# A change to a kernel

A Trainium2 kernel in raw Bass. Each change is traced through the code before it is run; then its result is given, and at the end why.

## The inputs

From the reference program:

~~~python
kernel_name = 'mk_prb_d4_jaxref_r8_629be7'
~~~

The reference program's inputs, by name, type and shape:

~~~text
L0_attn_x: float32 [4, 256, 512]
L0_attn_wq: float32 [512, 512]
L0_attn_wk: float32 [512, 512]
L0_attn_wv: float32 [512, 512]
L0_attn_wo: float32 [512, 512]
L0_ffn_gate_qweight: int32 [64, 1376]
L0_ffn_gate_scales: float32 [4, 1376]
L0_ffn_gate_qzeros: int32 [4, 172]
L0_ffn_gate_g_idx: int32 [512]
L0_ffn_up_qweight: int32 [64, 1376]
L0_ffn_up_scales: float32 [4, 1376]
L0_ffn_up_qzeros: int32 [4, 172]
L0_ffn_up_g_idx: int32 [512]
L0_ffn_down_qweight: int32 [172, 512]
L0_ffn_down_scales: float32 [10, 512]
L0_ffn_down_qzeros: int32 [10, 64]
L0_ffn_down_g_idx: int32 [1376]
L1_attn_w_qkv: float32 [768, 512]
L1_attn_b_qkv: float32 [768]
L1_attn_w_o: float32 [512, 512]
L1_attn_b_o: float32 [512]
L1_ffn_W_gate: float32 [1376, 512]
L1_ffn_W_up: float32 [1376, 512]
L1_ffn_W_down: float32 [512, 1376]
L2_attn_Wq: float32 [512, 4096]
L2_attn_bq: float32 [4096]
L2_attn_Wk: float32 [512, 4096]
L2_attn_bk: float32 [4096]
L2_attn_Wv: float32 [512, 4096]
L2_attn_bv: float32 [4096]
L2_attn_Wo: float32 [4096, 512]
L2_attn_bo: float32 [512]
L2_attn_gq: float32 [4096]
L2_attn_gk: float32 [4096]
L2_ffn_w1: float32 [1376, 512]
L2_ffn_w3: float32 [1376, 512]
L2_ffn_w2: float32 [512, 1376]
L2_ffn_lora_A1: float32 [16, 512]
L2_ffn_lora_B1: float32 [1376, 16]
L2_ffn_lora_A3: float32 [16, 512]
L2_ffn_lora_B3: float32 [1376, 16]
L2_ffn_lora_A2: float32 [16, 1376]
L2_ffn_lora_B2: float32 [512, 16]
L3_attn_wq_w: float32 [512, 512]
L3_attn_wq_b: float32 [512]
L3_attn_wk_w: float32 [16, 512]
L3_attn_wk_b: float32 [16]
L3_attn_wv_w: float32 [16, 512]
L3_attn_wv_b: float32 [16]
L3_attn_wo_w: float32 [512, 512]
L3_attn_wo_b: float32 [512]
L3_ffn_w1: float32 [1792, 512]
L3_ffn_w1_scale: float32 [14, 4]
L3_ffn_w3: float32 [1792, 512]
L3_ffn_w3_scale: float32 [14, 4]
L3_ffn_w2: float32 [512, 1792]
L3_ffn_w2_scale: float32 [4, 14]
~~~

## The kernel

This version passes the check below. Parts that the changes do not touch are left out, as marked.

~~~python
from contextlib import ExitStack
import numpy as np
import concourse.bass as bass
from concourse import mybir
P = 128
BATCH, SEQ, D = 4, 256, 512
TOK = BATCH * SEQ
HALF = 512
NH = TOK // HALF
KT = D // P
SLOTS = 4
HEADS, HD = 32, 16
# ... lines 13 to 23 left out
H2, HD2 = 32, 128
# ... lines 25 to 54 left out
def constants():
# ... lines 56 to 63 left out
    half = ang[:, np.arange(P) % (HD // 2)].T
# ... lines 65 to 75 left out
        for part in range(4):
# ... lines 77 to 79 left out
    shift = np.zeros((P, 1), np.int32)
# ... lines 81 to 84 left out
        self.sem, self.by = sem, by
        self.count = 1
    def reserve(self, n):
        base = self.count
        self.count += n
        return base
# ... lines 91 to 93 left out
def build(nc, t, out):
    ctx = ExitStack()
    with ctx:
# ... lines 97 to 112 left out
        shift = sb("shift", [P, 1], I32)
# ... lines 114 to 136 left out
        nat = sb("nat", [P, SLOTS, D])
        with ExitStack() as own:
            p_front = own.enter_context(nc.sbuf_tensor("p_front", [P, 2 * SLOTS, 512], F32))
        w_hi = sb("w_hi", [P, SLOTS, D], F32R)
        w_lo = sb("w_lo", [P, SLOTS, D], F32R)
# ... lines 142 to 218 left out
        KH = KT // 2
        rms, ssq, raw2, sq2, rms_rows, ws, ws_hi, mids = arena(
# ... lines 221 to 274 left out
        lo = sig("lo", "dve")
# ... lines 276 to 320 left out
        sq_done = sig("sq_done", "act")
        raw_done = [sig("raw_q_done", "dve"), sig("raw_k_done", "dve")]
# ... lines 323 to 328 left out
        ssq_done = sig("ssq_done", "pool")
# ... lines 330 to 358 left out
        def at(half):
            return slice(half * HALF, (half + 1) * HALF)
# ... lines 361 to 385 left out
        def sp_slot(sp, s, i):
            if s.tw is not None and (s.prev or not (isinstance(i, int) and i < SLOTS)):
                sp.wait_ge(vturned.sem, s.vt0 + before(i, SLOTS) - lag(s, i))
            elif isinstance(i, int) and i < SLOTS or s.mode == "direct":
                sp.wait_ge(lo.sem, s.lo0 + before(i, SLOTS))
# ... lines 391 to 399 left out
        def pe_turn(pe, s, i, j, views):
            pe.wait_ge(loaded[j].sem, loaded_count(s, i, j))
            pe.wait_ge(lo.sem, s.lo0 + before(i, 2))
# ... lines 403 to 411 left out
        def dve_turn(dve, s, i, j, parts):
# ... lines 413 to 416 left out
            dve.wait_ge(lo.sem, s.lo0 + before(i, 2))
# ... lines 418 to 454 left out
        def dve_dequant(dve, s, i, j, parts):
            dve.wait_ge(unpacked.sem, s.un0 + i + 1)
            dve.wait_ge(turned.sem, s.turned0 + i + 1)
            dve.wait_ge(lo.sem, s.lo0 + before(i, 2))
# ... lines 459 to 498 left out
        def dve_lo(dve, s, i, j, parts):
# ... lines 500 to 503 left out
            ins.then_inc(lo.sem, 1)
        def pe_chunk(pe, s, i, j, rows, rhs, to, first=True, last=True, norm=None):
            pe.wait_ge(lo.sem, s.lo0 + i + 1)
# ... lines 507 to 691 left out
        def pool_sum(pool, s, half, k):
# ... lines 693 to 697 left out
            nc.gpsimd.tensor_tensor(s.sum[:, half, :], first, xT[:, k, at(half)], ALU.add).then_inc(ln_sums.sem, 1)
# ... lines 699 to 707 left out
        def act_squares(act, s, half):
            if half:
                act.wait_ge(step_a.sem, ln_turn(s, "var", 0))
            for k in range(KT):
                act.wait_ge(step_b.sem, s.b0 + KT * half + k + 1)
                nc.scalar.activation(s.sq[:, k, :], s.cen[:, k, at(half)], ACT.Square).then_inc(step_c.sem, 1)
        def dve_squares(dve, s, half):
            for k in range(1, KT):
# ... lines 716 to 718 left out
                nc.vector.tensor_tensor(s.sq[:, 0, :], s.sq[:, 0, :], s.sq[:, k, :], ALU.add).then_inc(step_d.sem, 1)
# ... lines 720 to 858 left out
        def sp_up(sp, s, opening=False, pair=None):
            def load(i, j, ft):
# ... lines 861 to 865 left out
                if s.mode == "dequant":
# ... lines 867 to 869 left out
                    v = nat[:, j, :].bitcast(I32).rearrange("p (k c) -> p k c", c=P)
                    for k in range(KT):
                        sp.dma_start(v[:, k, 0:n], each_word(w[k * words:(k + 1) * words, cols])).then_inc(loaded[j].sem, 16)
                else:
                    for dst, src in turn_loads(w[up_cols(s, ft), :], 0, D):
                        sp.dma_start(dst(j), src).then_inc(loaded[j].sem, 16)
            up_rounds(sp, s, load, lambda i, j, ft: None, opening, LEAD_LOAD, pair=pair)
        def pe_up_ahead(pe, s, i, j, ft):
            if s.mode == "dequant":
                pe_spread(pe, s, i, j, [D * (j % 2) + k * P for k in range(KT)], up_cols(s, ft))
# ... lines 880 to 882 left out
        def pe_up_half(pe, s, i, half, ks=range(KT)):
            to = acc[i % 2][half]
            for k in ks:
                r_hi, r_lo = xn(k, half)
                for x, (w, r) in enumerate(((w_hi, r_hi), (w_hi, r_lo), (w_lo, r_hi))):
# ... lines 888 to 891 left out
        def pe_up_half_first(pe, s, i, half):
            to = acc[i % 2][half]
            pe.wait_ge(lo.sem, s.lo0 + i + 1)
            for x, (w, r) in enumerate(((w_hi, xn_hi), (w_lo, xn_hi), (w_hi, xn_lo))):
# ... lines 896 to 903 left out
        def pe_up_first(pe, s):
# ... lines 905 to 910 left out
            pe.wait_ge(lo.sem, s.lo0 + 2)
            pe_up_half(pe, s, 1, 0)
            delta(4)
            pe.wait_ge(lo.sem, s.lo0 + 3)
# ... lines 915 to 918 left out
            pe.wait_ge(lo.sem, s.lo0 + 4)
# ... lines 920 to 1051 left out
        def pool_up_scale(pool, s, i, j, ft):
            if s.scales is not None:
                pool_scale(pool, s, i, j, D, s.scales[:, j % 2, bass.ds(ft, 1), :].rearrange("p o k -> p (o k)"))
# ... lines 1055 to 1097 left out
        def pe_wo_half(pe, s, half, m, ks=range(KT)):
            if 0 in ks:
                if m == 0:
                    pe.wait_ge(ot_lo.sem, s.att.tl + CHUNKS // 2 * (half + 1))
                pe.wait_ge(lo.sem, s.lo0 + m + 1)
                if m >= 2:
                    pe.wait_ge(out_read.sem, wo_evacuated(s, half, m - 2))
            for k in ks:
                r_hi, r_lo = s.rhs(k, half, P)
                for x, (w, r) in enumerate(((w_hi, r_hi), (w_hi, r_lo), (w_lo, r_hi))):
# ... lines 1108 to 1122 left out
        def dve_wo_tile(dve, s, half, m):
            dve.wait_ge((half0, used)[half].sem, (s.half00, s.used0)[half] + m + 1)
            x, a, b = xT[:, m, at(half)], acc[m % 2][half][:, :], s.chunks[m].get("bias")
            if b is None:
                ins = nc.vector.tensor_tensor(x, a, x, ALU.add)
            else:
                ins = nc.vector.scalar_tensor_tensor(x, a, b, x, ALU.add, ALU.add)
# ... lines 1130 to 1228 left out
        def dve_proj(dve, s, opening=False):
# ... lines 1230 to 1237 left out
            def work(i, j, c):
# ... lines 1239 to 1242 left out
                for half in range(NH):
# ... lines 1244 to 1246 left out
                    if c.get("bias") is None:
                        ins = nc.vector.tensor_tensor(x, a, x, ALU.add)
                    else:
                        ins = nc.vector.scalar_tensor_tensor(x, a, c["bias"], x, ALU.add, ALU.add)
# ... lines 1251 to 1265 left out
        def rows_chunk(w, r0, k0=0, **more):
            return dict(loads=turn_loads(w[r0:r0 + P, :], 0, D), parts=ALL, rows=[P] * KT, first=True, last=True, k0=k0,
# ... lines 1268 to 1290 left out
        def packed_down_chunks(w, width):
# ... lines 1292 to 1294 left out
            for m in range(KT):
                for kts in split_kts(nf, -(-nf // 4)):
# ... lines 1297 to 1299 left out
                    for k, kt in enumerate(kts):
                        rows = P if k < n - 1 else last
                        dst = (lambda j, k=k, rows=rows: nat[0:rows, j, k * P:(k + 1) * P].bitcast(I32))
                        loads.append((dst, each_word(w[kt * words:kt * words + rows // PACK, m * P:(m + 1) * P])))
                    found.append(dict(loads=loads, parts=whole(n, last), rows=[P] * (n - 1) + [last],
                                      kts=kts, cols=slice(m * P, (m + 1) * P), first=kts[0] == 0,
# ... lines 1306 to 1309 left out
        def dve_zeros(dve):
            r = slice(0, TABLE_ROWS)
# ... lines 1312 to 1315 left out
        def act_zeros(act):
            r = slice(0, TABLE_ROWS)
# ... lines 1318 to 1322 left out
        def dve_hots(dve):
            r = slice(0, TABLE_ROWS)
# ... lines 1325 to 1328 left out
            nc.vector.tensor_tensor(h, i, n, ALU.add).then_inc(hot_done.sem, 1)
# ... lines 1330 to 1332 left out
            for name, row, groups in TABLES:
                rows, n_in = slice(row, row + 4 * groups), F0 if name == "down" else D
# ... lines 1335 to 1337 left out
        def pool_scale_part(pool):
            r = slice(0, TABLE_ROWS)
            nc.gpsimd.tensor_copy(table[r, 1, :], scale_f[r, :]).then_inc(scale_done.sem, 1)
        def dve_scales(dve, part):
            r = slice(0, TABLE_ROWS)
            dve.wait_ge(scale_done.sem, part + 2)
            nc.vector.scalar_tensor_tensor(scale_f[r, :], table[r, 1, :], table_column((C_PART2, C_PART3)[part]), scale_f[r, :],
                                           ALU.mult, ALU.add).then_inc(scale_cut.sem, 1)
# ... lines 1346 to 1427 left out
        def rope_add(eng, e, s, n):
# ... lines 1429 to 1431 left out
            e.tensor_tensor(v, v, rot, ALU.add).then_inc(step_d.sem, 1)
# ... lines 1433 to 1457 left out
        def act_shift_rows(act, proj):
            s, rows = proj.heads, slice(ROWS, P)
# ... lines 1460 to 1476 left out
        def sp_in0_load(sp, s, i):
# ... lines 1478 to 1480 left out
            sp.dma_start(nat[:, i % SLOTS, :], t[f"L0_attn_w{kind}"][c * P:(c + 1) * P, :]).then_inc(loaded[i % SLOTS].sem, 16)
# ... lines 1482 to 1487 left out
        def pe_in0(pe, s, up):
            norm = s.norm
            def turn(i):
                pe_turn(pe, s, i, i % SLOTS, [nat[:, i % SLOTS, k * P:(k + 1) * P] for k in range(KT)])
# ... lines 1492 to 1498 left out
            BY_K = list(enumerate((k, w, r) for k in range(KT) for w, r in ((w_hi, xn_hi), (w_hi, xn_lo), (w_lo, xn_hi))))
            def piece(n, pairs=BY_K):
                tile, half = PIECES[n]
                if pairs[0][0] == 0:
                    pe.wait_ge(lo.sem, s.lo0 + tile + 1)
# ... lines 1504 to 1507 left out
            def first(n):
                tile, half = PIECES[n]
                pe.wait_ge(lo.sem, s.lo0 + tile + 1)
                order = list(enumerate((k, w, r) for w, r in ((w_hi, xn_hi), (w_lo, xn_hi), (w_hi, xn_lo)) for k in range(KT)))
# ... lines 1512 to 1544 left out
            pe.wait_ge(lo.sem, s.lo0 + s.n)
# ... lines 1546 to 1626 left out
        def dve_add(dve, s, pieces):
            for n in pieces:
# ... lines 1629 to 1631 left out
                nc.vector.tensor_tensor(v, v, rot, ALU.add).then_inc(step_d.sem, 1)
# ... lines 1633 to 1698 left out
        def sp_v0(sp, s):
            for c in range(QC):
                sp_slot(sp, s, c)
                sp.dma_start(nat[:, c, :], t["L0_attn_wv"][c * P:(c + 1) * P, :]).then_inc(loaded[c].sem, 16)
        def pe_v0(pe, s, opening=False):
            def turn(i):
                pe_turn(pe, s, i, i, [nat[:, i, k * P:(k + 1) * P] for k in range(KT)])
# ... lines 1706 to 1710 left out
            pe.wait_ge(lo.sem, s.lo0 + QC)
            for tt in range(s.tiles):
# ... lines 1713 to 1716 left out
                for k in range(KT):
                    for x, (r, w) in enumerate(((xn_hi, w_hi), (xn_lo, w_hi), (xn_hi, w_lo))):
# ... lines 1719 to 1733 left out
        def dve_v0(dve, s, opening=False):
# ... lines 1735 to 1739 left out
            rows = slice(ROWS, P)
# ... lines 1741 to 1750 left out
        STEPS = 6
        ALL_STEPS = STEPS * QC
# ... lines 1753 to 1774 left out
        JSTEPS = JOINT * STEPS
# ... lines 1776 to 1784 left out
        def plan_att(m, split):
            s = Stage()
            n = CHUNKS * STEPS
# ... lines 1788 to 1804 left out
        def sp_stack(sp, s, slot, two, stacks, parts, pair):
            rows = slice(pair * ST, (pair + 1) * ST)
# ... lines 1807 to 1820 left out
        def sp_units(sp, s, units):
# ... lines 1822 to 1824 left out
            for u in units:
# ... lines 1826 to 1829 left out
                if u >= UNIT_SLOTS:
                    sp.wait_ge(shifted.sem, s.sh + 2 * STEPS * (u - UNIT_SLOTS + 1))
# ... lines 1832 to 1835 left out
                for x, part in enumerate((0, 0, 1)):
                    for e in range(2):
                        rows = slice(x * ST + e * HD, x * ST + (e + 1) * HD)
# ... lines 1839 to 1843 left out
        def sp_att(sp, s):
            for b in range(BATCH):
# ... lines 1846 to 1858 left out
                for two in range(QC // 2):
                    c = slice(2 * two, 2 * two + 2)
                    sp_q_split(sp, s, [SPLIT_Q.index((n, b * SEQ // HALF)) for n in range(c.start, c.stop)])
                    qh, ql = (x[:, c, b * SEQ:(b + 1) * SEQ] for x in (s.m.hi, s.m.lo))
# ... lines 1863 to 1878 left out
        def q_parts(s, n):
            c, half = SPLIT_Q[n]
            return st_q[:, c, at(half)], s.m.hi[:, c, at(half)], s.m.lo[:, c, at(half)]
        def act_split(act, s, parts):
            for x in parts:
                if x in range(s.n):
                    q, hi, lo = q_parts(s, x)
# ... lines 1886 to 1890 left out
        def low_split(eng, e, s, n):
            q, hi, lo = q_parts(s, n)
            eng.wait_ge(split_hi.sem, s.hi0 + s.order.index(n) + 1)
            e.tensor_tensor(lo, q, hi.bitcast(F32), ALU.subtract).then_inc(q_split[n // QC].sem, 1)
# ... lines 1895 to 1905 left out
        def inside(i):
            return 0 <= i < CHUNKS
        def pe_att(pe, s):
            def scores(i, part):
                qt, h, nh = step_heads(part)
                n = STEPS * i + part
# ... lines 1912 to 1927 left out
            def tops(i):
                pe.wait_ge(max_done.sem, s.mx + STEPS * (i + 1))
# ... lines 1930 to 1936 left out
            def shift(i, part):
                n = STEPS * i + part
                if n >= 2:
                    pe.wait_ge(exp_done.sem, s.ex + n - 1)
                if part == 0:
                    pe.wait_ge(top_copied.sem, s.tc + i + 1)
                if n == 0:
                    pe.wait_ge(shift_rows.sem, s.neg + 1)
                o = bank[3 + n % 2]
                keys, queries = att_keys(s, i), att_queries(s, i)
                heads = 2 if part < PAIRS else 4
                nc.tensor.matmul(o.rearrange("p (h q) -> p h q", h=heads)[:, :, 0:P], mask16[:, :], bcast(ident16[:, :], heads),
                                 start=True, stop=False, skip_group_check=True)
                if part < PAIRS:
                    for e in range(2):
                        mm = nc.tensor.matmul(o[:, e * SEQ:(e + 1) * SEQ], keys[:, part, e, 0:P], queries[:, part, :],
                                              start=False, stop=e == 1, skip_group_check=True)
                else:
                    for x in range(4):
                        h = 4 * (part - PAIRS) + x
                        mm = nc.tensor.matmul(o[:, x * P:(x + 1) * P], keys[:, h // 2, h % 2, P:SEQ],
                                              queries[:, h // 2, P:SEQ], start=False, stop=x == 3, skip_group_check=True)
                mm.then_inc(shifted.sem, 1)
            def values(i, kb):
                chunk, seq, slot = att_place(s, i)
                pe.wait_ge(exp_done.sem, s.ex + STEPS * i + (STEPS if kb else PAIRS))
# ... lines 1963 to 1965 left out
                for e in range(2):
                    for pair in range(PAIRS):
                        h = 2 * pair + e
                        if kb:
                            p = att_p(s, STEPS * i + PAIRS + h // 4)[:, h % 4 * P:(h % 4 + 1) * P]
                        else:
                            p = att_p(s, STEPS * i + pair)[:, e * SEQ:(e + 1) * SEQ]
# ... lines 1973 to 2017 left out
            def joint():
                n_g = CHUNKS // JOINT
                def score(g, n):
                    if 0 <= g < n_g:
                        scores(JOINT * g + n // STEPS, n % STEPS)
                def turn(g, c):
                    if 0 <= g < n_g:
                        tops(JOINT * g + c)
                def shifts(g, *parts):
                    for n in parts if 0 <= g < n_g else ():
                        joint_shift(g, n)
                def out(g, c):
                    for kb in range(2) if 0 <= g < n_g else ():
# ... lines 2031 to 2036 stand in the diff
                    for n in range(3):
                        score(g + 2, 3 + n)
                        shifts(g + 1, n)
                    shifts(g + 1, 3)
                    score(g + 2, 6)
                    shifts(g + 1, 4)
                    score(g + 2, 7)
                    shifts(g + 1, 5)
                    score(g + 2, 8)
                    turn(g + 2, 0)
                    out(g, 1)
# ... lines 2048 to 2061 stand in the diff
                if inside(i):
                    values(i, 0)
                    values(i, 1)
                for part in range(3):
                    if inside(i + 2):
# ... lines 2067 to 2074 stand in the diff
                n = STEPS * i + part
                dve.wait_ge(s_ready.sem, s.sr + n + 1)
                if part == 0 and i >= 2:
                    dve.wait_ge(top_turned.sem, s.tt + i - 1)
                nc.vector.tensor_reduce(s.m.top[:, i % 2, qt, ROWS + h:ROWS + h + nh],
                                        bank[n % 3][:, :].rearrange("p (h k) -> p h k", h=nh), AX.X, ALU.max)\
                  .then_inc(max_done.sem, 1)
# ... lines 2082 to 2103 left out
            if s.m is heads1:
# ... lines 2105 to 2109 left out
                def joint_tops(g, first, last):
                    for n in range(first, last) if 0 <= g < n_g else ():
                        top(JOINT * g + n // STEPS, n % STEPS)
# ... lines 2113 to 2118 left out
                for g in range(-2, n_g + 1):
# ... lines 2120 to 2140 left out
                    if g == n_g - 2:
                        dve.wait_ge(shifted.sem, s.sh + CHUNKS * 3 // 4 * STEPS)
# ... lines 2143 to 2145 left out
            for part in range(STEPS):
                top(0, part)
            for i in range(-1, CHUNKS + 1):
                for part in range(3) if inside(i + 2) else ():
# ... lines 2150 to 2153 left out
                for x, step in enumerate(norm_steps):
                    if inside(i - 1):
                        step(i - 1)
                    if inside(i + 2) and x < 3:
# ... lines 2158 to 2162 left out
                if i == CHUNKS - 2:
                    dve.wait_ge(shifted.sem, s.sh + CHUNKS * 3 // 4 * STEPS)
# ... lines 2165 to 2174 left out
        def act_att(act, s, wo):
# ... lines 2176 to 2182 left out
            def exps(i, part):
                n = STEPS * i + part
                act.wait_ge(shifted.sem, s.sh + n + 1)
                if n >= RING:
                    was, part_was = divmod(n - RING, STEPS)
# ... lines 2188 to 2235 left out
            for i in range(-1, CHUNKS + 2):
                if inside(i + 1):
                    shift_queries(i + 1)
                if inside(i - 2):
                    high_part(i - 2)
                for part in range(STEPS) if inside(i + 1) else ():
# ... lines 2242 to 2244 left out
        def pool_att(pool, s, adapter=None):
            def low_part(i):
                pool.wait_ge(ot_hi.sem, s.th + i + 1)
                nc.gpsimd.tensor_tensor(att_out(s, s.m.lo, i), s.m.o[:, i % 2, :], att_out(s, s.m.hi, i).bitcast(F32), ALU.subtract)\
# ... lines 2249 to 2256 left out
        PLAIN = SLOTS
        W_ROUNDS = H2 // 2
        def plan_qk2():
            s = plan_chunks(2 * H2, "direct", 1)
            units = H2 - PLAIN // 2
            hi.reserve(PLAIN + 3 * units - 2 * H2)
            lo.reserve(PLAIN + 3 * units - 2 * H2)
# ... lines 2264 to 2270 stand in the diff
            s.pr0, s.p40, s.mid0 = product.reserve(6 * units), product_4.reserve(units), mid.reserve(3 * units)
            return s
        def head(it, p):
            return 2 * it + p
        def unit(it, p):
            return 2 * it + p - PLAIN // 2
# ... lines 2277 to 2280 left out
        def has_before(it, p):
            return not (isinstance(it, int) and unit(it, p) == 0)
        def has_after(it, p):
            return not (isinstance(it, int) and head(it, p) == H2 - 1)
        def unit_rounds(eng, body):
            body(1)
            with eng.Fori(2, W_ROUNDS - 1) as it:
                body(it)
            body(W_ROUNDS - 1)
        def unit_weights(p):
            q, k = nat[:, 2 * p, :], nat[:, 2 * p + 1, :]
            c1, c2 = slice(0, KH * P), slice(KH * P, D)
# ... lines 2293 to 2296 left out
        def sp_qk2(sp, s, opening=False):
            def load(i, j, h):
                w = t["L2_attn_W" + "qk"[j % 2]].rearrange("(k p) n -> p k n", p=P)
                sp.dma_start(nat[:, j, :].rearrange("p (k c) -> p k c", c=P), w[:, :, bass.ds(h * P, P)])\
                  .then_inc(loaded[j].sem, 16)
            def store(j, h):
                sp.wait_ge(raw_done[j % 2].sem, s.raw0[j % 2] + 2 * h + 2)
                sp.dma_start(qk_dram[bass.ds(h, 1), j % 2, :, :].rearrange("o p c -> (o p) c"), raw2[:, j, :])\
# ... lines 2305 to 2310 left out
            for i in range(PLAIN):
                if i + LEAD_LOAD < 2 * PLAIN:
                    sp_slot(sp, s, i + LEAD_LOAD)
                    load(i + LEAD_LOAD, i + LEAD_LOAD - PLAIN, (i + LEAD_LOAD) // 2)
                store(i, i // 2)
            def body(it):
                for p in range(2):
                    if not (isinstance(it, int) and it == W_ROUNDS - 1):
                        sp.wait_ge(lo.sem, s.lo0 + PLAIN + 3 * unit(it, p) + 3)
# ... lines 2320 to 2326 left out
            store(SLOTS - 1, H2 - 1)
# ... lines 2328 to 2330 left out
        def pe_qk2(pe, s):
            for i in range(PLAIN):
                pe.wait_ge(raw_done[i % 2].sem, s.raw0[i % 2] + 2 * (i // 2))
# ... lines 2334 to 2336 left out
            def weights(x, p):
                if x == "11":
                    return w_hi[:, 2 * p, 0:KH * P], w_lo[:, 2 * p, 0:KH * P]
                if x == "12":
                    return w_hi[:, 2 * p, KH * P:D], w_lo[:, 2 * p, KH * P:D]
                if x == "22":
                    return w_hi[:, 2 * p + 1, KH * P:D], w_lo[:, 2 * p + 1, KH * P:D]
                return ws_hi[:, p, x, :], ws_lo[:, p, x, :]
            def tokens(x, k):
                if x == "11":
                    return xn(k, 0)
                if x == "21":
                    return xn(KH + k, 0)
                if x == "22":
                    return xn(KH + k, 1)
                return xs_hi[x][k], xs_lo[x][k]
            def multiply(to, a, p, b, first, last):
                a_hi, a_lo = weights(a, p)
                for k in range(KH):
                    c = slice(k * P, (k + 1) * P)
                    b_hi, b_lo = tokens(b, k)
                    for x, (w, r) in enumerate(((a_hi, b_hi), (a_hi, b_lo), (a_lo, b_hi))):
                        mm = nc.tensor.matmul(bank[to][:, :], w[:, c], r, start=first and k == 0 and x == 0,
# ... lines 2360 to 2365 stand in the diff
                for p in range(2):
                    h, n = head(it, p), unit(it, p)
                    lo_at = s.lo0 + PLAIN + 3 * n
# ... lines 2369 to 2375 stand in the diff
                    multiply(W_E[p], 0, p, 0, True, False).then_inc(product.sem, 1)
                    if has_before(it, p):
                        fourth(*unit_before(it, p))
                    pe.wait_ge(mid.sem, s.mid0 + 3 * n + 1)
                    multiply(W_A[p], 1, p, 1, False, False).then_inc(product.sem, 1)
                    if isinstance(it, int) and it == 1:
                        pe.wait_ge(raw_done[0].sem, s.raw0[0] + PLAIN)
# ... lines 2383 to 2388 left out
            fourth(W_ROUNDS - 1, 1)
        def act_qk2(act, s):
            def plain(i):
                for half in range(NH):
                    if half == 0:
                        act.wait_ge(half0.sem, s.half00 + i + 1)
                        act.wait_ge(small.sem, s.small0 + i + 1)
                        act.wait_ge(ssq_done.sem, s.ssq0)
                    else:
                        act.wait_ge(used.sem, s.used0 + i + 1)
                    nc.scalar.activation(sq2[:, i, at(half)], acc[i % 2][half][:, :], ACT.Square,
                                         bias=b2s[:, i:i + 1]).then_inc(sq_done.sem, 1)
            def high(it, p):
                n = unit(it, p)
                unit_loaded(act, s, it, p)
                if isinstance(it, int) and it == 1:
                    act.wait_ge(used.sem, s.used0 + 2 * p + 2)
# ... lines 2406 to 2411 stand in the diff
            def high_sums(it, p):
                n = unit(it, p)
                act.wait_ge(ws_pool.sem, s.wp0 + 2 * n + 2)
                act.wait_ge(ws_dve.sem, s.wd0 + 2 * n + 2)
                nc.scalar.activation(ws_hi[:, p, :, :], ws[:, p, :, :], ACT.Copy).then_inc(hi.sem, 1)
            def keep(x, to, it, p, done, read):
                act.wait_ge(product.sem, s.pr0 + done)
                act.wait_ge(*read)
                nc.scalar.activation(mids[:, x, :], bank[to[p]][:, :], ACT.Copy).then_inc(mid.sem, 1)
            def square(it, p, x):
                j = 2 * p + x
                i = 4 * it + j
                act.wait_ge(raw_done[x].sem, s.raw0[x] + 2 * head(it, p) + 2)
                act.wait_ge(ssq_done.sem, s.ssq0 + i + 1)
                nc.scalar.activation(sq2[:, j, :], raw2[:, j, :], ACT.Square).then_inc(sq_done.sem, 1)
            def body(it):
                for p in range(2):
                    n, h = unit(it, p), head(it, p)
                    after, before_ = unit_after(it, p), unit_before(it, p)
                    if has_after(it, p):
                        high(*after)
                    keep(0, W_A, it, p, 6 * n + 1, (raw_done[0].sem, s.raw0[0] + 2 * h - 1))
# ... lines 2434 to 2439 stand in the diff
                    if has_before(it, p):
                        square(*before_, 1)
            act_hi(act, s, LEAD, LEAD, ALL)
            plain(0)
            plain(1)
# ... lines 2445 to 2454 stand in the diff
            dve_lo(dve, s, i, j, ALL)
        def dve_qk2(dve, s):
            def plain(i):
                for half in range(NH):
                    dve.wait_ge(sq_done.sem, s.sq0 + 2 * i + half + 1)
                    nc.vector.tensor_scalar(raw2[:, i, at(half)], acc[i % 2][half][:, :], cols2[:, i % 2, i // 2:i // 2 + 1],
                                            None, ALU.add).then_inc(raw_done[i % 2].sem, 1)
            def sums(it, p):
                n = unit(it, p)
                a11, a12, a21, a22 = unit_weights(p)
                dve.wait_ge(ws_pool.sem, s.wp0 + 2 * n + 2)
                nc.vector.tensor_tensor(ws[:, p, 1, :], a22, ws[:, p, 2, :], ALU.subtract)\
                  .then_inc(ws_dve.sem, 1)
                dve.wait_ge(ws_dve.sem, s.wd0 + 2 * n + 1)
                nc.vector.tensor_tensor(ws[:, p, 3, :], a12, ws[:, p, 1, :], ALU.subtract)\
# ... lines 2470 to 2480 stand in the diff
                h, n = head(it, p), unit(it, p)
                dve.wait_ge(product.sem if done else product_4.sem, s.pr0 + 6 * n + done if done else s.p40 + n + 1)
                if half == x:
                    dve.wait_ge(stored[j].sem, s.st0[j] + 16 * it)
                dst, b = raw2[:, j, at(half)], cols2[:, x, bass.ds(h, 1)]
                if kept is None:
                    ins = nc.vector.tensor_scalar(dst, bank[to[p]][:, :], b, None, ALU.add)
                else:
                    dve.wait_ge(mid.sem, s.mid0 + 3 * n + kept + 1)
                    ins = nc.vector.scalar_tensor_tensor(dst, bank[to[p]][:, :], b, mids[:, kept, :], ALU.add, ALU.add)
                ins.then_inc(raw_done[x].sem, 1)
# ... lines 2492 to 2499 left out
            def body(it):
                for p in range(2):
                    after, before_ = unit_after(it, p), unit_before(it, p)
                    if has_before(it, p):
                        second_k(*before_)
                    if has_after(it, p):
                        sums(*after)
                        low(*after, 0)
                    if has_before(it, p):
                        first_k(*before_)
                    if has_after(it, p):
                        low(*after, 1)
                        low(*after, 2)
# ... lines 2513 to 2524 left out
            second_k(W_ROUNDS - 1, 1)
            first_k(W_ROUNDS - 1, 1)
        def pool_token_sums(pool, s):
            done = s.xs0
            x11, x12, x21, x22 = (lambda part, k: xn_parts(part, k, 0), lambda part, k: xn_parts(part, k, 1),
                                  lambda part, k: xn_parts(part, KH + k, 0), lambda part, k: xn_parts(part, KH + k, 1))
# ... lines 2531 to 2537 left out
            ks = range(KH)
            for n, a, b in ((0, x12, x11), (2, x22, x12)):
# ... lines 2540 to 2543 left out
                for k in ks:
                    op(xs[n][k], xs[n][k], xs_t[n][k], ALU.add)
            settle()
            for n, a, of in ((1, x22, 0), (3, x21, 1)):
# ... lines 2548 to 2550 left out
                for k in ks:
                    op(xs[n][k], xs[n][k], a(1, k), ALU.add)
# ... lines 2553 to 2561 left out
            assert done == s.xs0 + 18 * KH
        def xn_parts(part, k, half):
            return (xn_hi, xn_lo)[part][:, k, at(half)].bitcast(F32)
        def pool_qk2(pool, s):
            def sums(it, p):
                n = unit(it, p)
# ... lines 2568 to 2572 left out
                nc.gpsimd.tensor_tensor(ws[:, p, 0, :], a21, a22, ALU.add).then_inc(ws_pool.sem, 1)
            def plain(i):
                for half in range(NH):
                    pool.wait_ge(sq_done.sem, s.sq0 + 2 * i + half + 1)
                    pool.wait_ge(ssq_done.sem, s.ssq0 + 2 * i + half)
                    v = ssq[:, i % 2, at(half)]
                    nc.gpsimd.tensor_tensor(v, v, sq2[:, i, at(half)], ALU.add).then_inc(ssq_done.sem, 1)
            def add(it, p, x):
                i = 4 * it + 2 * p + x
                pool.wait_ge(sq_done.sem, s.sq0 + PLAIN + i + 1)
                pool.wait_ge(ssq_done.sem, s.ssq0 + PLAIN + i)
                nc.gpsimd.tensor_tensor(ssq[:, x, :], ssq[:, x, :], sq2[:, 2 * p + x, :], ALU.add).then_inc(ssq_done.sem, 1)
            def body(it):
                for p in range(2):
                    if has_after(it, p):
                        sums(*unit_after(it, p))
                    for x in range(2) if has_before(it, p) else ():
                        add(*unit_before(it, p), x)
            pool.wait_ge(used.sem, s.used0)
            nc.gpsimd.memset(ssq[:, :, :], 0.0).then_inc(ssq_done.sem, 1)
            sums(1, 0)
# ... lines 2594 to 2601 stand in the diff
            s = Stage()
            s.a0, s.b0, s.c0 = step_a.reserve(2 * len(PARTS)), step_b.reserve(len(PARTS)), step_c.reserve(3)
            s.spread = [bank[0], bank[1], bank[6], bank[7]]
            return s
        def pe_rms(pe, s):
            for n, half in PARTS:
                for tt in range(TT):
                    x = half * HALF + tt * P
                    mm = nc.tensor.matmul(acc[n][half][:, tt:tt + 1], ssq[:, n, x:x + P], cst[:, C_MEAN2:C_MEAN2 + 1],
# ... lines 2611 to 2629 left out
        def dve_rms(dve, s):
            for m in range(KT):
                nc.vector.tensor_scalar(xT[:, m, :], xT[:, m, :], bo2[:, m:m + 1], None, ALU.add)
# ... lines 2633 to 2646 left out
        GROUPS2 = H2 // GRP2
# ... lines 2648 to 2680 left out
        def sp_att2(sp, s):
            def load_wv(g):
                for k in range(KT):
                    sp.wait_ge(lo.sem, s.lo0 + KT * g - KT + k + 1 if not isinstance(g, int) or g > 0 else s.lo0)
                    sp.dma_start(nat[:, k, :], t["L2_attn_Wv"][k * P:(k + 1) * P, bass.ds(g * GRP2 * HD2, GRP2 * HD2)])\
# ... lines 2686 to 2718 left out
        def pe_att2(pe, s, norm, up):
            def scores(g, n):
# ... lines 2721 to 2726 left out
                for qt in range(2):
                    q = slice(b * SEQ + qt * P, b * SEQ + (qt + 1) * P)
# ... lines 2729 to 2732 left out
            def values(g, n):
# ... lines 2734 to 2736 left out
                if n in (8, 9):
                    pe.wait_ge(lo.sem, s.lo0 + KT * (g + 1) + 2 * part + 2)
                if part == 0 and real(i - 1, s.v):
                    pe.wait_ge(v_copied.sem, s.vc + i)
                for k in (2 * part, 2 * part + 1):
                    for y, (a, w) in enumerate(((xn_hi, w_hi), (xn_lo, w_hi), (xn_hi, w_lo))):
# ... lines 2743 to 2799 left out
        def act_att2(act, s, opening=False):
# ... lines 2801 to 2839 left out
            def split_wv(g, ks, done):
                for k in ks:
# ... lines 2842 to 2846 left out
                    nc.scalar.activation(w_hi[:, k, :], nat[:, k, :], ACT.Copy).then_inc(hi.sem, 1)
# ... lines 2848 to 2875 left out
        def dve_att2(dve, s, opening=False, ln=None, up=None):
# ... lines 2877 to 2887 left out
            def low_part(g, n):
                half, x, b = place(n)
                dve.wait_ge(o_hi_done.sem, s.oh + GSTEPS * g + n + 1)
                v = slice(b * SEQ, (b + 1) * SEQ)
                nc.vector.scalar_tensor_tensor(o2_lo[:, half, x, v], bank[4 + n % 2][:, 0:SEQ], bv2[:, x:x + 1],
                                               o2_hi[:, half, x, v].bitcast(F32), ALU.add, ALU.subtract)\
# ... lines 2894 to 2908 left out
            def add(g, n):
                half, m = wo_place(2 + n // 2)
                dve.wait_ge(wo_done.sem, s.wd + 8 * g - 6 + n // 2 + 1)
                nc.vector.tensor_tensor(xT[:, m, at(half)], bank[6 + m % 2][:, :], xT[:, m, at(half)], ALU.add)\
                  .then_inc(out_read.sem, 1)
# ... lines 2914 to 2916 left out
            def split_wv(g, ks):
                for k in ks:
                    split(hi.sem, s.hi0 + KT * g + k + 1, w_hi[:, k, :], w_lo[:, k, :], nat[:, k, :], lo.sem)
            def body(g):
                for n in range(GSTEPS):
                    i = GSTEPS * g + n
                    if n == 2 and real(g, GROUPS2):
                        if real(g - 1, GROUPS2):
                            dve.wait_ge(o_lo_done.sem, s.ol + GSTEPS * g)
                        nc.vector.tensor_scalar(bv2[:, :], cols2[:, 2, bass.ds(GRP2 * g, GRP2)], 0.0, None, ALU.add)\
# ... lines 2927 to 2940 left out
                    if n % 2 == 0 and real(8 * g - 6 + n // 2, s.o) and not tail(g, n, 4):
                        add(g, n)
# ... lines 2943 to 2954 left out
            dve_close(dve, ln, up, lambda m: add(GROUPS2, 4 + 2 * m))
# ... lines 2956 to 2969 left out
        def dve_adapter(dve, s):
# ... lines 2971 to 2976 left out
            for k0 in range(0, n, 16):
                k = slice(k0, min(k0 + 16, n))
# ... lines 2979 to 2997 left out
        def pool_adapter(pool, s, ops=None):
            width = s.to.shape[1]
            v, to = lora_f[s.buf][0:LORA_ROWS, 0:width], s.to[0:LORA_ROWS, :]
            for n in range(s.ops) if ops is None else ops:
# ... lines 3002 to 3015 left out
                else:
                    nc.gpsimd.tensor_tensor(v, v, to, ALU.add).then_inc(adapter_split.sem, 1)
# ... lines 3018 to 3023 left out
        def rhs_out(m):
            return lambda k, half, rows: (m.hi[:, k, at(half)], m.lo[:, k, at(half)])
        def dest(x, b=None, factor=1.0):
            return lambda half: (x[:, at(half)], b, factor)
        def qkv1():
            w = t["L1_attn_w_qkv"]
            k, v = (rows_chunk(w, D + n * P, tile=tile, to=dest(x, bias1[:, QC + n:QC + n + 1]))
                    for n, x, tile in ((0, st_k[:, 0, :], 0), (1, st_v[:, 0, :], QC + 1)))
            found = [k]
            for c in range(QC):
                q = rows_chunk(w, 0, tile=1 + c, to=dest(st_q[:, c, :], bias1[:, c:c + 1]))
                src = w[0:D, :].rearrange("(v c d) (k b j) -> c b v (d k) j", c=QC, d=HD, b=QUADS, j=QUAD)
                q["loads"] = [((lambda j, b=b: nat[b * QUAD:(b + 1) * QUAD, j, :]), src[c, b]) for b in range(QUADS)]
                found.append(q)
            return found + [v]
        def qkv3():
# ... lines 3040 to 3042 left out
            for n, x, tile, name in ((0, st_k[:, 0, :], 0, "wk"), (1, st_v[:, 0, :], QC + 1, "wv")):
                c = rows_chunk(w, 0, tile=tile, to=dest(x, bias3[:, QC + n:QC + n + 1]))
                src = t[f"L3_attn_{name}_w"].rearrange("(o d) (k b j) -> b o (d k) j", o=1, b=QUADS, j=QUAD)
                c["loads"] = [((lambda j, b=b: nat[b * QUAD:(b + 1) * QUAD, j, :]), src[b].broadcast_to([DUP, HD * KT, QUAD]))
# ... lines 3047 to 3049 left out
        def wo(w, b=None, by_key_head=False):
            found = []
            for m in range(KT):
# ... lines 3053 to 3055 left out
                if by_key_head:
                    c["by_key_head"] = True
                    c["loads"] = [(lambda j: nat[:, j, :], w[m * P:(m + 1) * P, :].rearrange("p (b x) -> b p x", b=QUADS))]
# ... lines 3059 to 3083 left out
        adapters += [plan_adapter(0, adapters[0], [(0, D, t["L2_ffn_lora_A1"]), (D, D, t["L2_ffn_lora_A3"])],
                                  ast[:, :, :].rearrange("p a b -> p (a b)"), 1),
                     plan_adapter(1, adapters[1], [(0, D, t["L2_ffn_lora_B2"])], b2st[:, :], 0)]
# ... lines 3087 to 3335 left out
def kernel(**inputs):
# ... lines 3337 to 3340 left out
    cst, shift = constants()
    for name, a in (*inputs.items(), ("cst", cst), ("shift", shift)):
        arrays[f"in_{name}"] = a = np.ascontiguousarray(a)
        t[name] = nc.dram_tensor(f"in_{name}", a.shape, mybir.dt.from_np(a.dtype), kind="ExternalInput").ap()
    out = nc.dram_tensor("out", (BATCH, SEQ, D), F32, kind="ExternalOutput").ap()
    build(nc, t, out)
    return run_bass_kernel_spmd(nc, [arrays], core_ids=[0]).results[0]["out"]
~~~

## The check

Each version is built for the chip and then run in the instruction-level simulator with its race detector on. The run must end, and the outputs must be finite and agree with the reference within bounds. A version can fail by a data race, a semaphore race, a deadlock, NaN or inf, wrong values, a read of memory that it has not written, or a refusal by the build. The simulator fills memory that was never written with NaN and refuses most reads of bytes that still belong to an earlier tile.

## Change 1, to the kernel above

~~~diff
--- before.py
+++ after.py
@@ -2031,6 +2031,7 @@
                         joint_values(g, c, kb)
                 for g in range(-2, n_g):
                     for n in range(3):
+                        shifts(g, 9 + n)
                         score(g + 2, n)
                     turn(g + 1, 1)
                     out(g, 0)
@@ -2048,14 +2049,15 @@
                     for n in range(3):
                         shifts(g + 1, 6 + n)
                         score(g + 2, 9 + n)
-                    shifts(g + 1, 9, 10, 11)
             if s.m is heads1:
                 return joint()
             for part in range(STEPS):
                 scores(0, part)
             for i in range(-1, CHUNKS):
-                if inside(i + 2):
-                    for part in range(3):
+                for part in range(3):
+                    if inside(i):
+                        shift(i, 3 + part)
+                    if inside(i + 2):
                         scores(i + 2, part)
                 if inside(i + 1):
                     tops(i + 1)
@@ -2067,8 +2069,6 @@
                         scores(i + 2, 3 + part)
                     if inside(i + 1):
                         shift(i + 1, part)
-                for part in range(3, STEPS) if inside(i + 1) else ():
-                    shift(i + 1, part)
         def dve_att(dve, s, wo, turns):
             def top(i, part):
                 qt, h, nh = step_heads(part)
@@ -2264,7 +2264,7 @@
             used.count -= 2 * H2 - PLAIN
             s.out0 = out_read.count
             s.half00, s.small0 = half0.reserve(PLAIN), small.reserve(PLAIN)
-            s.sq0, s.ssq0 = sq_done.reserve(PLAIN + 2 * H2), ssq_done.reserve(PLAIN + 2 * H2 + 1) + 1
+            s.sq0, s.ssq0 = sq_done.reserve(PLAIN + 2 * H2 + 1), ssq_done.reserve(PLAIN + 2 * H2 + 2) + 1
             s.raw0 = [x.reserve(2 * H2) for x in raw_done]
             s.st0 = [x.reserve(16 * H2 // 2) for x in stored]
             s.xs0, s.wp0, s.wd0 = xs_done.reserve(18 * KH), ws_pool.reserve(2 * units), ws_dve.reserve(2 * units)
@@ -2360,6 +2360,7 @@
                                               stop=last and k == KH - 1 and x == 2, skip_group_check=True)
                 return mm
             def fourth(it, p):
+                pe.wait_ge(lo.sem, s.lo0 + PLAIN + 3 * unit(it, p) + 3)
                 pe.wait_ge(raw_done[1].sem, s.raw0[1] + 2 * head(it, p) + 1)
                 multiply(W_A[p], "22", p, 3, False, True).then_inc(product_4.sem, 1)
             def body(it):
@@ -2369,7 +2370,7 @@
                     pe.wait_ge(lo.sem, lo_at + 1)
                     pe.wait_ge(raw_done[1].sem, s.raw0[1] + 2 * h - 2)
                     multiply(W_A[p], "11", p, "11", True, False).then_inc(product.sem, 1)
-                    pe.wait_ge(lo.sem, lo_at + 3)
+                    pe.wait_ge(lo.sem, lo_at + 2)
                     pe.wait_ge(raw_done[0].sem, s.raw0[0] + 2 * h - 2)
                     if not has_before(it, p):
                         pe.wait_ge(xs_done.sem, xs_done.count)
@@ -2406,6 +2407,8 @@
                 else:
                     act.wait_ge(product.sem, s.pr0 + 6 * n - 6)
                 nc.scalar.activation(w_hi[:, 2 * p, :], nat[:, 2 * p, :], ACT.Copy).then_inc(hi.sem, 1)
+            def high_last(it, p):
+                n = unit(it, p)
                 if not (isinstance(it, int) and it == 1):
                     act.wait_ge(product_4.sem, s.p40 + n - 1)
                 nc.scalar.activation(w_hi[:, 2 * p + 1, KH * P:D], nat[:, 2 * p + 1, KH * P:D], ACT.Copy).then_inc(hi.sem, 1)
@@ -2434,6 +2437,7 @@
                     keep(1, W_E, it, p, 6 * n + 2, (raw_done[1].sem, s.raw0[1] + 2 * h - 1))
                     if has_after(it, p):
                         high_sums(*after)
+                        high_last(*after)
                     if has_before(it, p):
                         square(*before_, 0)
                     keep(2, W_A, it, p, 6 * n + 3, (raw_done[0].sem, s.raw0[0] + 2 * h))
@@ -2445,10 +2449,13 @@
             high(1, 0)
             plain(2)
             high_sums(1, 0)
+            high_last(1, 0)
             plain(3)
             unit_rounds(act, body)
             square(W_ROUNDS - 1, 1, 0)
-            square(W_ROUNDS - 1, 1, 1)
+            for half in (1, 0):
+                act.wait_ge(raw_done[1].sem, s.raw0[1] + 2 * H2 - half)
+                nc.scalar.activation(sq2[:, SLOTS - 1, at(half)], raw2[:, SLOTS - 1, at(half)], ACT.Square).then_inc(sq_done.sem, 1)
         def dve_qk2_ahead(dve, s, i, j, h):
             nc.vector.tensor_scalar(b2s[:, j:j + 1], cols2[:, j % 2, bass.ds(h, 1)], 0.0, None, ALU.add)\
               .then_inc(small.sem, 1)
@@ -2470,11 +2477,11 @@
                   .then_inc(ws_dve.sem, 1)
             def low(it, p, x):
                 dve.wait_ge(hi.sem, s.hi0 + PLAIN + 3 * unit(it, p) + x + 1)
-                if x == 2:
+                if x == 1:
                     nc.vector.tensor_tensor(ws_lo[:, p, :, :], ws[:, p, :, :], ws_hi[:, p, :, :].bitcast(F32), ALU.subtract).then_inc(lo.sem, 1)
                     return
-                c = (slice(0, D), slice(KH * P, D))[x]
-                nc.vector.tensor_tensor(w_lo[:, 2 * p + x, c], nat[:, 2 * p + x, c], w_hi[:, 2 * p + x, c].bitcast(F32),
+                c, j = ((slice(0, D), 2 * p), None, (slice(KH * P, D), 2 * p + 1))[x]
+                nc.vector.tensor_tensor(w_lo[:, j, c], nat[:, j, c], w_hi[:, j, c].bitcast(F32),
                                         ALU.subtract).then_inc(lo.sem, 1)
             def evacuate(it, p, x, half, to, done, kept):
                 j = 2 * p + x
@@ -2594,8 +2601,11 @@
             for i in range(PLAIN):
                 plain(i)
             unit_rounds(pool, body)
-            for x in range(2):
-                add(W_ROUNDS - 1, 1, x)
+            add(W_ROUNDS - 1, 1, 0)
+            for half in (1, 0):
+                pool.wait_ge(sq_done.sem, s.sq0 + PLAIN + 2 * H2 + 1 - half)
+                v = ssq[:, 1, at(half)]
+                nc.gpsimd.tensor_tensor(v, v, sq2[:, SLOTS - 1, at(half)], ALU.add).then_inc(ssq_done.sem, 1)
         PARTS = [(n, half) for n in range(2) for half in range(NH)]
         TT = HALF // P
         def plan_rms():
~~~

### Trace

1. The hunks, in order.
   - `joint()`: `shifts(g+1, 9, 10, 11)` leaves the end of a trip. `shifts(g, 9+n)` goes before `score(g+2, n)` in the next trip (score banks 0-2, shift banks 3-4, `shifted`).
   - Plain `pe_att`: `shift(i+1, 3..5)` becomes `shift(i, 3+part)` before `scores(i+2, part)`.
   - `plan_qk2`: one more `sq_done` and one more `ssq_done` reserved.
   - `fourth` gains a wait on `lo`, and the wait in the PE body drops from `lo_at + 3` to `lo_at + 2`.
   - ACT `high` is cut in two; `high_last` runs after `high_sums`, in the body and in the opening.
   - The last ACT square, on `sq2[:, 3, :]`, becomes two half squares with new waits.
   - DVE `low`: x=1 is now the `ws` split, x=2 the key-weight split.
   - Pool: the last add becomes two half adds on `ssq[:, 1]`.

2. Joint shifts: are any lost? Before, `shifts(g+1, 9..11)` ran for g+1 = 0..n_g-1. Now `shifts(g, 9+n)` runs for g = 0..n_g-1, and the guard in `shifts` drops g = -2 and -1. Same set, still in rising order, so the counts on `shifted` agree.

3. Could a score issued earlier block a shift behind it? In trip g, score (g+2, 0) now precedes shifts (g, 10) and (g, 11). A visible wait on `shifted` is `sp.wait_ge(shifted.sem, s.sh + 2 * STEPS * (u - UNIT_SLOTS + 1))` in `sp_units`; whether `sp_units` feeds the joint scores is in left-out lines. If unit u = g+2 feeds that score and UNIT_SLOTS were 2, the load would need all 12 shifts of group g, two of which sit behind the score. With 3 slots it needs only group g-1. UNIT_SLOTS and the waits of `scores` are in left-out lines, so this place stays open.

4. Plain attention. Trip i = -1 has no shift; trip CHUNKS-1 does `shift(CHUNKS-1, 3..5)`, so the set is complete. `values(i, kb)` waits on `exp_done` up to `STEPS * i + STEPS`, and every shift of chunk i is issued before it in trip i. ACT's `exps(i, ...)` come in its trip i-1, ahead of `shift_queries(i+1)`, while PE issues `tops(i+1)` after those shifts. The printed lines hold no cycle.

5. `hi` and `lo` order in qk2. ACT increments `hi` for query weights (+1), `ws_hi` (+2), then key weights (+3). DVE `low(x)` waits `hi0 + PLAIN + 3*unit + x + 1`: x=0 reads `w_hi[:, 2p]`, x=1 reads `ws_hi[:, p]`, x=2 reads `w_hi[:, 2p+1, KH*P:D]`. The three match. The tuple indexed by x has None only at 1, and x=1 returns before it is unpacked.

6. Does PE read weights before they are split? "11" needs `w_lo[:, 2p]`, covered by `lo_at + 1`. Products 0 and 1 need `ws_lo[:, p]`, covered by `lo_at + 2`. The key weights appear in `weights` only under "22", and `fourth` multiplies "22" after its own wait of +3. Part of the PE body is left out; the printed multiplies are covered.

7. Is the slot reuse safe, and does `high_last` hang? For unit n+1 it waits `product_4 >= p40 + n`, which is `fourth` of unit n-1. PE issues that in body n after products "11" and 0, before its wait on `mid`. `fourth(n-1)` wants `raw_done[1]` at 2h-1, given by `second_k(n-1)`, the first thing DVE does in body n, and `lo` of unit n-1, given in body n-2. DVE `low(n+1, 1)` now waits for `high_sums`, behind keeps 0 and 1; keep 1 needs `raw_done[1]` at 2h-1, already given by `second_k`. The chain advances. For it=1, `high` on the same engine has already waited on `used` at 2p+2.

8. Counts of the last squares. Plain squares raise `sq_done` by 8. Squares i = 4..62 add 59, giving sq0+67. The half squares give 68 and 69. Pool waits `sq0 + PLAIN + 2*H2 + 1 - half` = 68 for half 1, then 69 for half 0. These agree, as do the reservations.

9. Pool's `ssq[:, 1]`: the half adds have no wait on `ssq_done`. `add(W_ROUNDS - 1, 1, 0)` is i = 62 and waited for `ssq0 + PLAIN + 62`, the completion of add 61, the last writer of `ssq[:, 1]`. The two halves are disjoint. That side is ordered.

10. Who still reads `sq2[:, 3, :]` when the new half squares write it? Slot 3 is p=1, x=1. Its previous user is i = 4*14+3 = 59: Pool's `add(14, 1, 1)` reads `sq2[:, 3, :]`, and on completion `ssq_done` reaches ssq0+PLAIN+60 = ssq0+64. The removed `square(W_ROUNDS - 1, 1, 1)` had i = 63 and waited `ssq0 + i + 1` = ssq0+64, exactly that completion. The new lines wait only for `raw_done[1]` at raw0+63 and raw0+64.

11. Is the order restored elsewhere? ACT's preceding `square(W_ROUNDS - 1, 1, 0)` has i = 62 and waits ssq0+63, which is add 58. Squares 60 and 61 wait for less. So ACT has seen add 58 finish but not add 59, the next Pool instruction.

12. Could `raw_done[1]` carry it? DVE raises it after waits on `product`/`product_4`, `stored` and `mid`, that is PE, SP and ACT. Pool's order in unit 28's body is `sums` for unit 29, then adds 58 and 59. The only Pool signal feeding those engines is `ws_pool`, and its last increment precedes add 59. After add 59 Pool signals only through `ssq_done`. No printed line ties add 59 to the last `second_k` or `first_k`. Lines of the SP store and the DVE tail are left out, but nothing printed there waits on `ssq_done`.

13. The Trainium skill's architecture page says that engines run in parallel and synchronize only through semaphores, so unsynced access to the same memory is a hazard. Here Pool reads `sq2[:, 3, :]` in add 59 and ACT overwrites both halves of it with no wait between. Plenty of other work normally separates them in time, so the values would probably be right; the missing order is the fault.

14. Weighing. The write-after-read race on `sq2` slot 3 follows from exact counts (64 required, 63 waited) and is unordered on every schedule. The possible deadlock of step 3 would be met earlier but depends on left-out lines. The qk2 reordering holds. The forecast is a data race between ACT's half squares and Pool's add 59.

Verdict before the run: it fails with a data race (chance of passing: 13 in 100).

### Result

The version failed with a data race.

~~~text
RaceCondition: Single-core race (core 0)
WRITE(sq2) without proper synchronization with prior op READ(sq2) which is Pool instruction #357, but this WRITE is only synchronized with Pool instructions through #356.
Prior Instruction I-20505 :  PL TensorTensor wait:S[ssq_done]>=65 out=[dt.float32@ssq_set+1024:[[2048, 128], [1, 1024]]] in=[dt.float32@ssq_set+1024:[[2048, 128], [1, 1024]], dt.float32@sq2_set+3072:[[4096, 128], [1, 1024]]] op=AluOpType.add  update:S[ssq_done]++1
Current Instruction I-13829 : ACT Activation wait:S[raw_k_done]>=64 out=[dt.float32@sq2_set+3584:[[4096, 128], [1, 512]]] in=[dt.float32@raw2_set+3584:[[4096, 128], [1, 512]], 0, 1, 0] func=ActivationFunctionType.Square  update:S[sq_done]++1
~~~

## Trying a fix

Step 10 found it. Pool #357, waiting `ssq_done` >= 65, is add 59 (`ssq0` = 2); the ACT write waiting `raw_k_done` >= 64 is half 1. A repair can supply `ssq_done` >= 66, `ssq0 + 2 * H2`, once before both halves; the new loop dropped it.

~~~diff
--- before.py
+++ after.py
@@ -2454,4 +2454,5 @@
             unit_rounds(act, body)
             square(W_ROUNDS - 1, 1, 0)
+            act.wait_ge(ssq_done.sem, s.ssq0 + 2 * H2)
             for half in (1, 0):
                 act.wait_ge(raw_done[1].sem, s.raw0[1] + 2 * H2 - half)
~~~

The one wait stands before both half squares, so each follows the completion of add 59. That add needs only square 59, which ACT issued earlier, so no cycle arises, and no count changes. The remaining risk is a fault that the race hid: the readers of `ssq` after the split adds, or the moved shifts in a later attention, both resting partly on left-out lines. A pass is likely. Chance of passing: 85 in 100.

The patched version passed the check.

The run confirms the cure: the patched version passed in the simulator; it was not run on a chip. The wait restores the passing kernel's order of add 59 before the overwrite of `sq2[:, 3, :]`, and keeps both halves split; it gives up starting them before add 59 ends. The forecast's "That add needs only square 59" is too narrow: `pool.wait_ge(ssq_done.sem, s.ssq0 + PLAIN + i)` also needs add 58, which itself needs no later ACT work.

## Why change 1 failed

The deciding rule is in the code's counts and in the Trainium skill's architecture page: engines order each other only through semaphores. Before the change, `act.wait_ge(ssq_done.sem, s.ssq0 + i + 1)` inside `square` protected the slot. By that page a chip is exposed too: a late add 59 could sum new squares in place of old. Whether timing ever brings this about is not run.

The trace in hindsight. The forecast before the first run was right, and steps 10 to 12 decided it.

Two sentences are too broad, and neither touches the verdict. Step 4's "Trip i = -1 has no shift" holds only for the moved shifts 3 to 5: that trip still issues `shift(0, 0..2)` through the kept `shift(i + 1, part)`. Step 12's "only Pool signal" passes over `xs_done`, on which PE waits in the first unit, and the `ssq_done` waits of ACT's squares, which step 11 had counted.

Step 1's shift banks for `joint()` come from `shift`, since `joint_shift` is left out. Step 3's doubt rested on left-out lines. Step 4 and parts of steps 6, 7 and 12 also rested on left-out lines.

The patched version keeps the moved joint shifts, so the result settles step 3 in the simulator: no deadlock. It likewise supports the reordered `hi`/`lo` counts of steps 5 to 7, though no run tested those hunks alone. Step 13's guess that values would probably be right is not run.

To carry over. When a call to a helper is unrolled into pieces, list each wait inside the helper and find in front of the pieces either that wait or another that already gives its order, as the wait of add 62 does for Pool's half adds. A wait for new input does not by itself replace the wait that frees the output buffer from its previous reader on another engine.
